# A change to a kernel

A Trainium2 kernel in raw Bass. Each change is traced through the code before it is run; then its result is given, and at the end why.

## The inputs

From the reference program:

~~~python
kernel_name = 'mk_prb_d2_jaxref_r8_1b3f9f'
~~~

The reference program's inputs, by name, type and shape:

~~~text
L0_attn_seq: float32 [4, 256, 256]
L0_attn_w_norm: float32 [256]
L0_attn_w_qkv: float32 [256, 6144]
L0_attn_w_out: float32 [2048, 256]
L0_attn_pm: float32 [2, 32, 16, 64]
L0_ffn_weight: float32 [256, 256]
L0_ffn_bias: float32 [256]
L0_ffn_ln_gamma: float32 [256]
L0_ffn_ln_beta: float32 [256]
L1_attn_w_qkv: float32 [2560, 256]
L1_attn_w_o: float32 [256, 2048]
L1_ffn_w_fc: float32 [1024, 256]
L1_ffn_w_proj: float32 [256, 1024]
~~~

## The kernel

This version passes the check below. Parts that the changes do not touch are left out, as marked.

~~~python
from contextlib import ExitStack
import numpy as np
import concourse.bass as bass
from concourse import mybir
F32 = mybir.dt.float32
F32R = mybir.dt.float32r
BF16 = mybir.dt.bfloat16
ALU = mybir.AluOpType
ACT = mybir.ActivationFunctionType
AX = mybir.AxisListType
P = 128
B, SEQ, DIM = 4, 256, 256
KC = DIM // P
H, DH = 32, 64
# ... lines 15 to 18 left out
FF = 4 * DIM
# ... lines 20 to 25 left out
ITS = B * HKV
UNITS = 6
N_UNITS = ITS * UNITS
C_ID, C_MASK, C_EVEN, C_ONE, C_QC = (P * i for i in range(5))
C_QS, C_KC, C_KS, C_ALL = (C_QC + SEQ * i for i in range(1, 5))
def constants():
    c = np.zeros((P, C_ALL), np.float32)
    c[:, C_ID:C_ID + P] = np.eye(P)
    c[:, C_MASK:C_MASK + P] = np.where(np.arange(P)[None] > np.arange(P)[:, None], MASKED, 0.0)
    c[0:2 * H:2, C_EVEN:C_EVEN + P] = 1.0
    c[2 * H, C_EVEN:C_EVEN + P] = 1.0
    c[:, C_ONE:C_ONE + P] = 1.0
    inv = (1.0 / np.float32(THETA) ** (np.arange(0, DH, 2, dtype=np.float32) / np.float32(DH))).astype(np.float32)
    ang = np.arange(SEQ, dtype=np.float32)[None] * np.tile(inv, P // inv.size)[:, None]
    sign = np.where(np.arange(P) % DH < DH // 2, np.float32(-1), np.float32(1))[:, None]
    cos, sin = np.cos(ang).astype(np.float32), np.sin(ang).astype(np.float32) * sign
    c[:, C_QC:C_QC + SEQ] = cos * np.float32(DH ** -0.5)
    c[:, C_QS:C_QS + SEQ] = sin * np.float32(DH ** -0.5)
    c[:, C_KC:C_KC + SEQ] = cos
    c[:, C_KS:C_KS + SEQ] = sin
# ... lines 46 to 49 left out
def build(nc, seq, w_qkv0, w_out0, pm, w_ffn0, bias0, w_qkv1, w_o1, w_fc, w_proj, vec, const, out):
    with ExitStack() as ctx:
        def sb(name, shape, dt=F32):
            return ctx.enter_context(nc.sbuf_tensor(name, shape, dt))
        def sem(name):
            return ctx.enter_context(nc.semaphore(name))
        bank = [ctx.enter_context(nc.psum_tensor(f"bank{i}", [P, 512], F32)) for i in range(8)]
        cst = sb("cst", [P, C_ALL])
        ident = cst[:, C_ID:C_ID + P]
        ident_b = sb("ident_b", [P, P], BF16)
        mask_b = sb("mask_b", [P, 4, P], BF16)
        x = sb("x", [P, B, 2, DIM])
# ... lines 62 to 67 left out
        vecs = sb("vecs", [P, 3, KC])
        neg_half = sb("neg_half", [P, 2, 8])
        wsum = sb("wsum", [P, 4])
        wscale = sb("wscale", [P, 4])
        winv = sb("winv", [P, 4])
# ... lines 73 to 79 left out
        def at(name, offset, shape, dt=F32):
            ends[0] = max(ends[0], offset + 4 * int(np.prod(shape[1:])))
            return nc.alloc_sbuf_tensor_at(name, shape, dt, offset=base + offset)
        K = 1024
        y0 = at("y0", 0, [P, B, 2, DIM])
        qkvT = [at(f"qkvT_{w}", 20 * K * i, [P, KC, QKV1], F32R) for i, w in enumerate(("hi", "lo"))]
        xT = [at(f"xT_{w}", 40 * K + 8 * K * i, [P, KC, B * SEQ], F32R) for i, w in enumerate(("hi", "lo"))]
        fcT = at("fcT", 56 * K, [P, KC, FF], F32R)
        projT = at("projT", 64 * K, [P, FF // P, DIM], F32R)
        woT = [at(f"woT_{w}", 72 * K + 16 * K * i, [P, HC, DIM], F32R) for i, w in enumerate(("hi", "lo"))]
        nat_qkv = at("nat_qkv", 20 * K, [P, KC, QKV1])
        nat_fc = at("nat_fc", 56 * K, [P, KC, FF])
        nat_proj = at("nat_proj", 64 * K, [P, FF // P, DIM])
        nat_o = at("nat_o", 88 * K, [P, HC, DIM])
        wq0T = at("wq0T", 104 * K, [P, HC, DIM])
        wout0 = at("wout0", 120 * K, [P, HC, DIM])
        y1 = at("y1", 104 * K, [P, B, 2, DIM])
        ffn_h = [at(f"ffn_h{t}", k * K, [P, FF]) for t, k in enumerate((112, 116, 128, 132, 104, 108, 112, 116))]
        oT = [[at(f"oT{i}_{w}", k * K + 4 * K * j, [P, 4, SEQ], F32R) for j, w in enumerate(("hi", "lo"))]
              for i, k in enumerate((148, 64))]
        qT = [at(f"qT{i}", 120 * K + 8 * K * i, [P, HG, SEQ], F32R) for i in range(2)]
        raw = at("raw", 136 * K, [P, 2, 512])
        hT = [[at(f"hT{i}_{w}", 140 * K + 8 * K * i + 4 * K * j, [P, FF // P, P], F32R) for j, w in enumerate(("hi", "lo"))]
              for i in range(2)]
        prob = [at(f"prob{i}", 56 * K + 2 * K * i, [P, 512]) for i in range(3)]
        probT = [at(f"probT_{w}", k * K, [P, 4, 512], F32R) for w, k in (("hi", 104), ("lo", 112))]
        yT_full = at("yT_full", 156 * K, [P, B, 512])
        split = [at(f"split_{w}", 156 * K + 4 * K * i, [P, 2, 2, SEQ], F32R) for i, w in enumerate(("hi", "lo"))]
        rope_a = at("rope_a", 164 * K, [P, 2, 512])
        rope_b = at("rope_b", 168 * K, [P, 2, 512])
        kT = [at(f"kT{i}", k * K, [P, HKV, 2, SEQ], F32R) for i, k in enumerate((172, 140))]
        turned = at("turned", 180 * K, [P, 2, 512])
        v = [at(f"v{i}", 188 * K + 4 * DH * 33 * i, [P, 33 * DH], F32R) for i in range(2)]
        blk_k = at("blk_k", 140 * K, [P, HC * 68])
        blk_v = at("blk_v", 140 * K + 4 * 68 * HC, [P, HC * 68])
        small = at("small", 149 * K, [P, 4, 2 * H * B])
        m0 = at("m0", 153 * K, [2 * H + 1, DIM])
        gT = at("gT", 154 * K, [2 * H, DIM])
        g0 = at("g0", 155 * K, [P, KC, 2 * H])
        xrT = at("xrT", 172 * K, [P, KC, B * P])
        probT0 = at("probT0", 176 * K, [2 * H + 1, B * P])
        nat_ffn0 = at("nat_ffn0", 178 * K, [P, KC, DIM])
        ffn0T = at("ffn0T", 178 * K, [P, KC, DIM], F32R)
        pmT = at("pmT", 184 * K, [P, 2, 2, HC])
# ... lines 124 to 129 stand in the diff
        ld_wq0 = [sem(f"ld_wq0_{i}") for i in range(WQ0_PIECES)]
        ld_wout = [sem(f"ld_wout_{i}") for i in range(WQ0_PIECES)]
        ld_qkv = [sem(f"ld_qkv_{i}") for i in range(3)]
        s_dve = sem("s_dve")
        yT_in, full_done, x_hi, xr_done = sem("yT_in"), sem("full_done"), sem("x_hi"), sem("xr_done")
        w_hi, w_lo = sem("w_hi"), sem("w_lo")
        root_in, root_out = sem("root_in"), sem("root_out")
        const_done = sem("const_done")
# ... lines 138 to 144 stand in the diff
        gT_done, g_T = sem("gT_done"), sem("g_T")
        g_full, g_done, m_full, m_done = sem("g_full"), sem("g_done"), sem("m_full"), sem("m_done")
        s0_full, s0_out = sem("s0_full"), sem("s0_out")
        e_in, e_out, prob0, p0_T, p0_done = sem("e_in"), sem("e_out"), sem("prob0"), sem("p0_T"), sem("p0_done")
        o0_full, o0_added = sem("o0_full"), sem("o0_added")
        y1_T, y1_hi, y1_lo = sem("y1_T"), sem("y1_hi"), sem("y1_lo")
        f_fac, f_fc, f_gelu, f_norm, f_y, f_T, f_hi, f_lo, f_out, f_add = (
            sem("f_" + n) for n in ("fac", "fc", "gelu", "norm", "y", "T", "hi", "lo", "out", "add"))
        full = {6: sem("full6"), 7: sem("full7")}
        out_full, out_added = sem("out_full"), sem("out_added")
        v_zero = sem("v_zero")
        raw_done, rope_done, split_done = sem("raw_done"), sem("rope_done"), sem("split_done")
        turn_landed = [sem(f"turn_landed{i}") for i in range(2)]
        placed = [sem(f"placed{i}") for i in range(2)]
        s_full, s_max, s_exp, t_full, t_hi, t_lo, pv_done = (sem(n) for n in
                                                             ("s_full", "s_max", "s_exp", "t_full", "t_hi", "t_lo", "pv_done"))
        v_hi, v_done, rs_done, s_norm, o_hi, o_done = sem("v_hi"), sem("v_done"), sem("rs_done"), sem("s_norm"), sem("o_hi"), sem("o_done")
        stored = sem("stored")
        block = ctx.enter_context(nc.Block())
        BANK_O, BANK_OUT = 4, 5
        BANKS_S = (0, 1, 7)
# ... lines 166 to 169 left out
        def fills_at(it, u):
# ... lines 171 to 175 left out
            if u == 4 and g == 1 and b + 1 < B:
                return [("k", b + 1)]
            if u == 4 and g == 2 and b + 1 < B:
# ... lines 179 to 189 left out
        PLACE = {f: (BANK_OF[n], BANK_OF[:n].count(BANK_OF[n])) for n, f in enumerate(FILL)}
# ... lines 191 to 198 left out
        def filled_by(engine, f):
            b, n = PLACE[f]
            engine.wait_ge(full[b], n + 1)
            return bank[b]
# ... lines 203 to 210 left out
        def unit_columns(u):
            c, heads, h, _ = unit_heads(u)
# ... lines 213 to 216 left out
        def score_bank(n):
            return bank[BANKS_S[n % 3]]
        def group_at(n):
            it, u = n // UNITS, n % UNITS
            if u not in GROUP_AT:
                return None
            back, i = GROUP_AT[u]
            return (it + back, i) if 0 <= it + back < ITS else None
        def group_place(it, i):
            c, j = unit_heads(GROUPS[i][0])[0], 2 * (i // 2)
            return [w[:, j:j + 2, P * c:P * c + P] for w in oT[it % 2]]
        def group_bank():
            return bank[BANK_O][:, 0:2 * P].rearrange("p (j q) -> p j q", q=P)
        def v_blocks(par):
            return v[par][:, 0:32 * DH].rearrange("p (g c w z d) -> p g c w z d", g=HKV, c=2, w=2, z=2)
        def hidden_bank(half):
            return bank[7 if half else 4]
        def unit_places(n):
            what, j = W_UNITS[n]
            if what == "qkvT":
                return [w[:, :, 256 * j:256 * j + 256] for w in (nat_qkv, *qkvT)]
            return [w[:, 2 * j:2 * j + 2, :] for w in (nat_o, *woT)]
        def y1_bank(b):
            return bank[(7, 4, 5, 6)[b]]
        def out0_bank(b):
# ... lines 242 to 248 stand in the diff
                own = slice(piece * i, piece * i + piece)
# ... lines 250 to 260 stand in the diff
            sp.dma_start(cst[:, C_QC:C_ALL], const[:, C_QC:C_ALL]).then_inc(ld["rope"], 16)
            sp.dma_start(nat_qkv[:, :, 1024:2048], w_qkv1[:, :, 1024:2048]).then_inc(ld_qkv[2], 16)
            sp.dma_start(nat_o[:, :, :], w_o1).then_inc(ld["o"], 16)
            rows = out.rearrange("b (p e) d -> p b e d", e=2)
            def turn_halves(n):
                sp.wait_ge(raw_done, n + 1)
                if n >= 2:
                    sp.wait_ge(rope_done, rotated(n - 2))
                d = DH // 2
                for at_row in range(0, P, DH):
                    lower, upper = slice(at_row, at_row + d), slice(at_row + d, at_row + DH)
                    sp.dma_start(turned[lower, n % 2, :], raw[upper, n % 2, :]).then_inc(turn_landed[n % 2], 16)
                    sp.dma_start(turned[upper, n % 2, :], raw[lower, n % 2, :]).then_inc(turn_landed[n % 2], 16)
            def place_heads(n):
                what, *which = BLOCKS[n]
                sp.wait_ge(split_done, n + 1)
                if what == "q":
                    it, half = which
                    if it == 1:
                        sp.wait_ge(f_T, 2 * 4)
                    if it >= 2:
                        sp.wait_ge(s_full, (it - 2) * UNITS + 3 * half + 3)
                else:
                    b = which[0]
                    if b >= 2:
                        sp.wait_ge(s_full, (b - 1) * HKV * UNITS)
                for w in range(2):
                    for s in range(2):
                        src = split[s][DH * w:DH * w + DH, n % 2, :, :].bitcast(F32)
                        if what == "q":
                            sp.dma_start(qT[it % 2][DH * s:DH * s + DH, 4 * half + w:4 * half + 4:2, :].bitcast(F32), src).then_inc(placed[n % 2], 16)
                        else:
                            for z in range(2):
                                sp.dma_start(kT[b % 2][DH * z:DH * z + DH, w:HKV:2, s, :].bitcast(F32), src).then_inc(placed[n % 2], 16)
            turn_halves(0)
            for n in range(len(BLOCKS)):
                if n + 1 < len(BLOCKS):
                    turn_halves(n + 1)
                place_heads(n)
                if BLOCKS[n][0] == "q" and BLOCKS[n][2] == 1 and BLOCKS[n][1] in (7, 11, 15):
                    b = BLOCKS[n][1] // HKV - 1
                    sp.wait_ge(out_added, b + 1)
                    sp.dma_start(rows[:, b, :, :], x[:, b, :, :]).then_inc(stored, 16)
            sp.wait_ge(out_added, B)
            sp.dma_start(rows[:, B - 1, :, :], x[:, B - 1, :, :]).then_inc(stored, 16)
            sp.wait_ge(stored, 16 * B)
        @block.scalar
        def _(act):
            act.dma_start(vecs[:, :, :], vec).then_inc(ld["vec"], 16)
# ... lines 310 to 317 stand in the diff
            act.wait_ge(g_full, 1)
            nc.scalar.activation(gT[:, :], bank[6][0:2 * H, 0:DIM], ACT.Copy).then_inc(gT_done, 1)
            act.wait_ge(ld["vec"], 16)
            def turned_x(b):
                return bank[b][:, :].rearrange("p (k t) -> p k t", k=KC)
            def keys_x(b):
                act.wait_ge(yT_in, b + 1)
                for k in range(KC):
                    ins = nc.scalar.activation(xrT[:, k, P * b:P * b + P], turned_x(b)[:, k, P:2 * P], ACT.Identity,
                                               scale=vecs[:, 2, k:k + 1])
                ins.then_inc(xr_done, 1)
            def whole_x(b):
                for k in range(KC):
                    ins = nc.scalar.activation(yT_full[:, b, 256 * k:256 * k + 256], turned_x(b)[:, k, :], ACT.Identity,
                                               bias=vecs[:, 1, k:k + 1], scale=vecs[:, 0, k:k + 1])
                ins.then_inc(full_done, 1)
            keys_x(0)
            keys_x(1)
            act.wait_ge(g_T, 1)
# ... lines 337 to 352 stand in the diff
            def weight_hi(n):
                what, j = W_UNITS[n]
                if what == "woT":
                    act.wait_ge(ld["o"], 16)
                else:
                    act.wait_ge(ld_qkv[0 if j >= 8 else 1 + j // 4], 16)
                nat, hi, _ = unit_places(n)
                nc.scalar.activation(hi, nat, ACT.Copy).then_inc(w_hi, 1)
            def weights_hi(first, end):
                for n in range(first, end):
                    weight_hi(n)
            def normal1(b):
                act.wait_ge(nb_done, b + 1)
                for t in (2 * b, 2 * b + 1):
                    ins = nc.scalar.activation(y1[:, b, t % 2, :], x[:, b, t % 2, :], ACT.Identity, bias=tok[:, 3, t:t + 1],
                                               scale=tok[:, 0, t:t + 1])
                ins.then_inc(y1_done, 1)
            def tokens_hi(b):
                act.wait_ge(y1_T, b + 1)
                ps = y1_bank(b)[:, :].rearrange("p (k e t) -> p k t e", k=KC, e=2)
                for k in range(KC):
                    ins = nc.scalar.activation(xT[0][:, k, SEQ * b:SEQ * b + SEQ].rearrange("p (t e) -> p t e", e=2),
                                               ps[:, k, :, :], ACT.Copy)
                ins.then_inc(y1_hi, 1)
            def empty(fills):
                for f in fills:
                    if f[0] != "v":
# ... lines 380 to 383 left out
                        nc.scalar.activation(raw[:, n % 2, :], ps[:, :], ACT.Copy).then_inc(raw_done, 1)
            def gelu(t):
# ... lines 386 to 388 left out
                for half in range(2):
                    ins = nc.scalar.activation(ffn_h[t][:, 512 * half:512 * half + 512],
                                               bank[2 * (t % 2) + half][:, :], ACT.Gelu, scale=ffac[:, t, 0:1])
                ins.then_inc(f_gelu, 1)
            def hidden_hi(t, half):
                if 0 <= t < TILES:
                    act.wait_ge(f_T, 2 * t + half + 1)
                    nc.scalar.activation(hT[t % 2][0][:, 4 * half:4 * half + 4, :],
                                         hidden_bank(half)[:, :].rearrange("p (k n) -> p k n", k=4),
                                         ACT.Copy).then_inc(f_hi, 1)
            def probs(n):
                it, u = n // UNITS, n % UNITS
                act.wait_ge(s_max, n + 1)
                _, heads, _, wide = unit_heads(u)
# ... lines 403 to 408 left out
            def probs_T(n):
# ... lines 410 to 412 left out
                nc.scalar.activation(probT[0][:, n % 4, :], bank[2 + n % 2][:, :], ACT.Copy).then_inc(t_hi, 1)
            def heads_hi(it, i):
                act.wait_ge(pv_done, it * 4 + i + 1)
                nc.scalar.activation(group_place(it, i)[0], group_bank(), ACT.Copy).then_inc(o_hi, 1)
# ... lines 417 to 431 left out
            for step in range(STEPS):
# ... lines 433 to 436 left out
                if step < B - 1:
                    tokens_hi(step + 1)
                empty(FILLS_IN.get(step, ()))
                if step < B - 2:
                    normal1(step + 2)
                if step == 1:
                    sign(2, nat_proj[:, :, :], projT[:, :, :], tern_proj)
                if step == TILES - 1:
                    nc.scalar.activation(table_use[:, 0:1], table_use[:, 1:2], ACT.Exp)
                if step == WCOL_STEP:
                    act.wait_ge(wcol_full, 1)
                    nc.scalar.activation(wcol[:, :], bank[6][:, 0:DIM], ACT.Copy).then_inc(wcol_done, 1)
# ... lines 449 to 457 left out
        def _(pool):
# ... lines 459 to 464 left out
                own = v[par][:, :].rearrange("p (n d) -> p n d", d=DH)[:, 0:33:2, :]
                pool.memset(own.bitcast(F32), 0.0).then_inc(v_zero, 1)
            pool.wait_ge(zeroed, 3)
            def root(a, n):
                pool.wait_ge(root_in, n)
                pool.tensor_tensor(a, a, neg_half[:, 0:a.shape[1], 0:a.shape[2]], ALU.pow).then_inc(root_out, 1)
            def own(ins, n):
                ins.then_inc(rope_done, 1)
                pool.wait_ge(rope_done, n)
            root(tok[:, 0:1, :], 1)
            root(tok[:, 4:5, :], 2)
            def weight_lo(n):
                pool.wait_ge(w_hi, n + 1)
                nat, hi, lo = unit_places(n)
                pool.tensor_tensor(lo, nat, hi.bitcast(F32), ALU.subtract).then_inc(w_lo, 1)
            def weights_lo(first, end):
                for n in range(first, end):
                    weight_lo(n)
            def batch_root(b):
                own = slice(2 * b, 2 * b + 2)
# ... lines 485 to 490 stand in the diff
                pool.tensor_tensor(xT[1][:, :, at], yT_full[:, b, :].rearrange("p (k t) -> p k t", k=KC),
                                   xT[0][:, :, at].bitcast(F32), ALU.subtract).then_inc(lo0_done, 1)
            weights_lo(0, 2)
            batch_root(0)
            weights_lo(2, 3)
            batch_root(1)
            batch_root(2)
            made = [0]
            def own_done(ins):
                made[0] += 1
                own(ins, made[0])
            def rope_products(n):
                at = C_KC if BLOCKS[n][0] == "k" else C_QC
                cos, sin = (cst[:, a:a + SEQ].rearrange("p (j t) -> p j t", j=1).to_broadcast([P, 2, SEQ]) for a in (at, at + SEQ))
                whole, half, a, z = (t[:, n % 2, :].rearrange("p (j t) -> p j t", j=2) for t in (raw, turned, rope_a, rope_b))
                pool.wait_ge(raw_done, n + 1)
                pool.tensor_tensor(a, whole, cos, ALU.mult)
                pool.wait_ge(turn_landed[n % 2], 64 * (n // 2 + 1))
                own_done(pool.tensor_tensor(z, half, sin, ALU.mult))
            def rope_sums(n):
# ... lines 511 to 514 left out
                pool.tensor_tensor(hi, a, z, ALU.add)
                own_done(pool.tensor_tensor(a, a, z, ALU.add))
                pool.tensor_tensor(lo, a, hi.bitcast(F32), ALU.subtract).then_inc(split_done, 1)
            def tile_root(t):
                root(ffac[:, t:t + 1, 1:2], t + B + 3)
            def mean_part(t):
# ... lines 521 to 523 left out
                pool.tensor_tensor(mcol[:, :], wcol[:, :], ffac[:, t, 4:5].to_broadcast([P, DIM]), ALU.mult).then_inc(mean_made, 1)
                pool.wait_ge(mean_made, t + 1)
                part = x[:, t // 2, t % 2, :]
                pool.tensor_tensor(part, part, mcol[:, :], ALU.add).then_inc(f_mean, 1)
# ... lines 528 to 532 left out
            pool.wait_ge(ld["rope"], 16)
# ... lines 534 to 550 left out
            for n in range(4, len(BLOCKS)):
                rope_products(n)
                rope_sums(n)
                weights_lo(2 * n + 1, min(2 * n + 3, len(W_UNITS)))
                if n - 4 < TILES:
                    mean_part(n - 4)
        @block.vector
        def _(dve):
            count = [0]
            def link(ins):
                count[0] += 1
                ins.then_inc(s_dve, 1)
                dve.wait_ge(s_dve, count[0])
            def ask(dst, src, eps):
                dve.tensor_scalar(dst, src, eps, None, ALU.add).then_inc(root_in, 1)
            def layer_stats(tiles):
                for t in tiles:
                    ins = dve.bn_stats(stats[:, t, :], x[:, t // 2, t % 2, :])
                link(ins)
                for t in tiles:
                    ins = dve.bn_aggr(mv[:, t, :], stats[:, t, :])
# ... lines 572 to 577 stand in the diff
            dve.wait_ge(ld["pm"], 16)
            dve.wait_ge(blk_zero, 1)
            dve.wait_ge(zeroed, 1)
            for w, blk in enumerate((blk_k, blk_v)):
                own = blk[:, :].rearrange("p (c n) -> p c n", n=68)
                for s in range(2):
# ... lines 584 to 594 stand in the diff
            link(dve.tensor_scalar(ms, var, EPS_LN, None, ALU.add))
            link(dve.reciprocal(ms, ms))
            link(dve.tensor_tensor(ms, ms, var, ALU.mult))
            link(dve.tensor_scalar(c, ms, EPS_LN, None, ALU.add))
            link(dve.reciprocal(c, c))
            link(dve.tensor_scalar(ms, ms, EPS_RMS, None, ALU.add))
            dve.tensor_tensor(f1, ms, c, ALU.mult).then_inc(root_in, 1)
            dve.wait_ge(root_out, 1)
            for t in range(8):
                ins = dve.tensor_scalar(y0[:, t // 2, t % 2, :], x[:, t // 2, t % 2, :], mean[:, t:t + 1], rc[:, t:t + 1],
                                        ALU.subtract, ALU.mult)
                if t % 2:
# ... lines 607 to 624 stand in the diff
                at = slice(2 * H * b, 2 * H * b + 2 * H)
                ins = dve.tensor_scalar(small[:, 3, at], bank[6][:, at], f1[:, 2 * b + 1:2 * b + 2], DH ** -0.5, ALU.mult, ALU.mult)
            ins.then_inc(s0_out, 1)
            dve.wait_ge(s0_out, 1)
            pair = small[:, :, :].rearrange("p w (n j) -> p w n j", j=2)
            top = small[:, 2, 0:H * B]
            link(dve.tensor_tensor(top, pair[:, 3, :, 0], pair[:, 3, :, 1], ALU.max))
# ... lines 632 to 643 stand in the diff
                return dve.reciprocal(winv[:, n:n + 1], winv[:, n:n + 1])
            dve.wait_ge(sum_out, 2)
            link(weight_scale(1, bank[5][:, 1:2]))
            rounded(nat_fc[:, :, :], winv[:, 1:2])
            def add0(b):
                dve.wait_ge(o0_full, b + 1)
                dve.tensor_tensor(x[:, b, :, :], x[:, b, :, :], out0_bank(b)[:, :].rearrange("p (e n) -> p e n", e=2),
                                  ALU.add).then_inc(o0_added, 1)
            def stats1(b):
                dve.wait_ge(o0_added, b + 1)
                layer_stats((2 * b, 2 * b + 1))
                own = slice(2 * b, 2 * b + 2)
                link(dve.tensor_scalar(r[:, own], var[:, own], EPS_LN, None, ALU.add))
                link(dve.reciprocal(ms[:, own], r[:, own]))
                link(dve.tensor_tensor(ms[:, own], ms[:, own], var[:, own], ALU.mult))
                dve.tensor_scalar(tok[:, 3, own], mean[:, own], -1.0, None, ALU.mult)
                ask(c[:, own], ms[:, own], EPS_BIT)
            def hidden_scale(b):
                dve.wait_ge(root_out, b + 3)
                own = slice(2 * b, 2 * b + 2)
                link(dve.reciprocal(f1[:, own], ms[:, own]))
                link(dve.tensor_tensor(f1[:, own], f1[:, own], ms[:, own], ALU.mult))
                dve.scalar_tensor_tensor(ffac[:, own, 0], c[:, own], wscale[:, 1:2], f1[:, own], ALU.mult, ALU.mult).then_inc(f_fac, 1)
            def tokens_lo(b):
                dve.wait_ge(y1_hi, b + 1)
                ps = y1_bank(b)[:, :].rearrange("p (k e t) -> p k t e", k=KC, e=2)
                for k in range(KC):
                    at = slice(SEQ * b, SEQ * b + SEQ)
                    ins = dve.tensor_tensor(xT[1][:, k, at].rearrange("p (t e) -> p t e", e=2), ps[:, k, :, :],
                                            xT[0][:, k, at].bitcast(F32).rearrange("p (t e) -> p t e", e=2), ALU.subtract)
# ... lines 674 to 680 left out
            dve.wait_ge(sum_out, 3)
            weight_scale(2, bank[3][:, 0:1]).then_inc(scaled, 1)
            dve.wait_ge(scaled, 1)
            def hidden_stats(t):
                dve.wait_ge(f_gelu, t + 1)
                dve.bn_stats(fstat[:, t, 0:6], ffn_h[t][:, 0:512])
                link(dve.bn_stats(fstat[:, t, 6:12], ffn_h[t][:, 512:1024]))
                link(dve.bn_aggr(fmv[:, t, :], fstat[:, t, :]))
                fm, fv = fmv[:, t, 0:1], fmv[:, t, 1:2]
                ask(ffac[:, t, 1:2], fv, EPS_BIT)
                link(dve.reciprocal(ffac[:, t, 2:3], fv))
                link(dve.tensor_tensor(ffac[:, t, 2:3], ffac[:, t, 2:3], fv, ALU.mult))
            def hidden_factors(t):
                dve.wait_ge(root_out, t + B + 3)
                link(dve.tensor_scalar(ffac[:, t, 3:4], ffac[:, t, 1:2], ffac[:, t, 2:3], wscale[:, 2:3], ALU.mult, ALU.mult))
                dve.tensor_scalar(ffac[:, t, 4:5], ffac[:, t, 3:4], fmv[:, t, 0:1], -1.0, ALU.mult, ALU.mult).then_inc(f_norm, 1)
# ... lines 697 to 700 left out
            def ffn_add(t):
                dve.wait_ge(f_out, t + 1)
                part = x[:, t // 2, t % 2, :]
                dve.scalar_tensor_tensor(part, bank[5][:, 0:DIM], ffac[:, t, 3:4], part, ALU.mult, ALU.add).then_inc(f_add, 1)
# ... lines 705 to 716 left out
            def maxima(n):
                dve.wait_ge(s_full, n + 1)
                _, heads, _, _ = unit_heads(n % UNITS)
                dve.tensor_reduce(neg_max[n // UNITS % 2][:, unit_columns(n % UNITS)],
                                  score_bank(n)[:, :].rearrange("p (h k) -> p h k", h=heads),
                                  AX.X, ALU.max, negate=True).then_inc(s_max, 1)
            def normalise(n):
                dve.wait_ge(s_exp, n + 1)
                _, heads, _, wide = unit_heads(n % UNITS)
                own = unit_columns(n % UNITS)
                par = n // UNITS % 2
                dve.reciprocal(rsum[par][:, own], sums[par][:, own]).then_inc(rs_done, 1)
# ... lines 729 to 733 left out
                dve.tensor_tensor(a, e, share, ALU.mult).then_inc(s_norm, 1)
            def probs_lo(n):
                dve.wait_ge(t_hi, n + 1)
                hi, lo = (w[:, n % 4, :] for w in probT)
                dve.tensor_tensor(lo, bank[2 + n % 2][:, :], hi.bitcast(F32), ALU.subtract).then_inc(t_lo, 1)
# ... lines 739 to 742 left out
            def add_out(b):
# ... lines 744 to 746 left out
                dve.tensor_tensor(dst, dst, bank[BANK_OUT][:, :].rearrange("p (e n) -> p e n", e=2), ALU.add).then_inc(out_added, 1)
# ... lines 748 to 765 left out
            rounded(nat_proj[:, :, :], winv[:, 2:3])
            hidden_scale(1)
            for step in range(1, STEPS):
                t = step - 1
                if t < TILES:
                    hidden_stats(t)
                    hidden_lo(t, 0)
                    hidden_lo(t, 1)
                    hidden_factors(t)
                if step in (1, 2):
                    tokens_lo(step + 1)
                    hidden_scale(step + 1)
                if t >= 1:
                    ffn_add(t - 1)
                empty(FILLS_IN.get(step, ()))
                for n in SLOTS_AT.get(step, ()):
                    slot(n)
            for n in range(sum(map(len, SLOTS_AT.values())), N_UNITS + 3):
                slot(n)
            add_out(B - 1)
        @block.tensor
        def _(pe):
            def transposes(ps, blocks):
# ... lines 789 to 795 stand in the diff
                for c in range(4 * i, 4 * i + 4):
                    ins = pe.matmul(bank[6][0:2 * H, 0:DIM], blk_k[:, 64 * c:64 * c + 64], wq0T[:, c, :], start=c == 0, stop=c == HC - 1)
                if i == WQ0_PIECES - 1:
                    ins.then_inc(g_full, 1)
            def m_products(i):
                pe.wait_ge(ld_wout[i], 16)
                for c in range(4 * i, 4 * i + 4):
                    ins = pe.matmul(bank[7][0:2 * H, 0:DIM], blk_v[:, 64 * c:64 * c + 64], wout0[:, c, :], start=c == 0, stop=c == HC - 1)
                if i == WQ0_PIECES - 1:
                    ins.then_inc(m_full, 1)
            def sum_up(n, ps):
                if n == 2:
                    pe.wait_ge(proj_sum, 1)
# ... lines 809 to 828 stand in the diff
                for k in range(KC):
# ... lines 830 to 843 stand in the diff
                        for s in range(2):
                            col = SEQ * b + P * e
                            pe.matmul(out0_bank(b)[:, DIM * e:DIM * e + DIM], xT[s][:, k, col:col + P], ffn0T[:, k, :],
                                      start=e == 0 and k == 0 and s == 0, stop=False, skip_group_check=True)
            def attention_0(b):
                for e in range(2):
                    p = probT0[:, P * b:P * b + P] if e else cst[0:2 * H + 1, C_EVEN:C_EVEN + P]
                    ins = pe.matmul(out0_bank(b)[:, DIM * e:DIM * e + DIM], p, m0[:, :], start=False, stop=e == 1,
                                    skip_group_check=True)
                ins.then_inc(o0_full, 1)
            def turn_tokens(b):
                pe.wait_ge(y1_done, b + 1)
                if b == 1:
                    pe.wait_ge(p0_done, 1)
# ... lines 858 to 869 stand in the diff
            pe.wait_ge(ld["bias"], 16)
            attention_0(0)
            attention_0(1)
# ... lines 873 to 885 stand in the diff
                col = SEQ * (t // 2) + t % 2
                for half in range(2):
                    n = 0
                    for k in range(KC):
                        for s in range(2):
                            ins = pe.matmul(bank[2 * (t % 2) + half][:, :], xT[s][:, k, col:col + 2 * P - 1:2],
                                            fcT[:, k, 512 * half:512 * half + 512], start=n == 0, stop=n == 3)
                            n += 1
                ins.then_inc(f_fc, 1)
            def hidden_T(t, half):
                pe.wait_ge(f_gelu, t + 1)
                if t:
                    pe.wait_ge(f_lo, 2 * t + half - 1)
                else:
                    pe.wait_ge(y1_lo, 1 if half else 2)
                transposes(hidden_bank(half), [ffn_h[t][:, P * k:P * k + P] for k in range(4 * half, 4 * half + 4)]).then_inc(f_T, 1)
            def proj(t):
                pe.wait_ge(f_lo, 2 * t + 2)
                if t >= 1:
                    pe.wait_ge(f_add, t)
# ... lines 906 to 909 left out
                for k in range(FF // P):
                    for s in range(2):
                        ins = pe.matmul(bank[5][:, 0:DIM], hT[t % 2][s][:, k, :], projT[:, k, :],
# ... lines 913 to 915 left out
            def column_sums():
                emptied(pe, ("v", 0))
                pe.wait_ge(tern_proj, 1)
                pe.wait_ge(ones_done, 1)
                for c in range(FF // P):
                    ins = pe.matmul(bank[6][:, 0:DIM], ones_r[:, :], projT[:, c, :], start=c == 0, stop=c == FF // P - 1)
# ... lines 922 to 929 left out
            def project_heads(f, b, cols):
# ... lines 931 to 933 left out
                if f == ("k", 0):
                    pe.wait_ge(o0_added, B)
                if f == ("q", 0, 1):
                    pe.wait_ge(y1_lo, B)
                if f == ("q", 1, 0):
                    pe.wait_ge(wcol_done, 1)
                for j in range(2):
                    i = 0
                    for s, w in W:
                        for k in range(KC):
                            at = cols + P * j
                            ins = pe.matmul(bank[place][:, SEQ * j:SEQ * j + SEQ], qkvT[w][:, k, at:at + P],
                                            xT[s][:, k, SEQ * b:SEQ * b + SEQ], start=i == 0, stop=i == 5)
                            i += 1
                ins.then_inc(full[place], 1)
            def project_values(f, b):
# ... lines 950 to 953 left out
                for c in range(2):
                    i = 0
                    for s, w in W:
                        for k in range(KC):
                            at = SEQ * b + P * c
                            ins = pe.matmul(bank[place][:, 256 * c:256 * c + 256], xT[s][:, k, at:at + P],
# ... lines 960 to 962 left out
            def fill(fills):
                for f in fills:
# ... lines 965 to 967 left out
                    elif f[0] == "k":
# ... lines 969 to 971 left out
            def scores(n):
# ... lines 973 to 980 left out
                elif n == 0:
                    pe.wait_ge(f_gelu, TILES - 1)
                elif n == 2:
# ... lines 984 to 991 left out
                pe.matmul(diag, ident_b[:, :], mask_b[:, 0:heads, :], start=False, stop=True,
                          skip_group_check=True).then_inc(s_full, 1)
            def prob_T(n):
# ... lines 995 to 997 left out
                elif n == 0:
# ... lines 999 to 1001 left out
                transposes(bank[2 + n % 2], [prob[n % 3][:, P * j:P * j + P] for j in range(4)]).then_inc(t_full, 1)
# ... lines 1003 to 1024 left out
            def project_out(it, half):
# ... lines 1026 to 1034 left out
                for e in range(2):
                    for s, w in W:
                        for j in (2 * half, 2 * half + 1):
                            first = g == 0 and half == 0 and e == 0 and (s, w) == (0, 0) and j == 0
                            final = g == HKV - 1 and half == 1 and e == 1 and (s, w) == (0, 1) and j == 3
                            ins = pe.matmul(bank[BANK_OUT][:, DIM * e:DIM * e + DIM], oT[it % 2][s][:, j, e:e + 2 * P - 1:2],
# ... lines 1041 to 1055 left out
            pe.wait_ge(const_done, 1)
            for step in range(STEPS):
# ... lines 1058 to 1061 left out
                if step < TILES:
                    fc(step)
                if step < B - 1:
# ... lines 1065 to 1078 left out
def laid_out(name, a):
# ... lines 1080 to 1085 left out
    if name == "L0_attn_pm":
        w, _, p, d = a.shape
        return a.reshape(w, HC, 2, p, d).transpose(2, 4, 3, 0, 1).reshape(P, p, w, HC)
    return a
def kernel(**inputs):
# ... lines 1091 to 1098 left out
    arrays["vec_dram"] = np.ascontiguousarray(np.stack([np.asarray(inputs[n]).reshape(KC, P) for n in _VECS]).transpose(2, 0, 1))
    args.append(nc.dram_tensor("vec_dram", (P, len(_VECS), KC), F32, kind="ExternalInput").ap())
    arrays["const_dram"] = constants()
    args.append(nc.dram_tensor("const_dram", (P, C_ALL), F32, kind="ExternalInput").ap())
    args.append(nc.dram_tensor("out_0_dram", (B, SEQ, DIM), F32, kind="ExternalOutput").ap())
# ... lines 1104 to 1106 left out
~~~

## The check

Each version is built for the chip and then run in the instruction-level simulator with its race detector on. The run must end, and the outputs must be finite and agree with the reference within bounds. A version can fail by a data race, a semaphore race, a deadlock, NaN or inf, wrong values, a read of memory that it has not written, or a refusal by the build. The simulator fills memory that was never written with NaN and refuses most reads of bytes that still belong to an earlier tile. The race detector takes semaphore waits and drains, with what follows from them, as order. Queue order serves between TensorE's matmuls and transposes, except in the row-tile case below; on another engine it does not order a compute instruction's write after an earlier compute instruction's read, whatever the distance. It also counts as data races, when nothing orders them, two engines on one PSUM bank and 32-partition quadrant, reads included; two matmuls from different row tiles of one tiling mode into one bank and quadrant; and two Pool instructions in which different Q7 cores both read or both write the same 16 partitions, the cores being counted from each operand's start partition. A wait on an engine's compute instruction covers its earlier compute instructions. Most reads of SBUF or PSUM bytes last written under another tensor's name are refused, padding included.

## Change 1, to the kernel above

~~~diff
--- before.py
+++ after.py
@@ -124,6 +124,7 @@
         ones_r = at("ones_r", 185 * K, [P, P], F32R)
         wcol = at("wcol", 186 * K, [P, DIM])
         mcol = at("mcol", 187 * K, [P, DIM])
+        idle_in = at("idle_in", 164 * K, [P, 512], BF16)
         abs_out = at("abs_out", 164 * K, [P, FF // P * DIM])
         assert base + ends[0] <= nc.sbuf_usable_end, (base, ends[0], nc.sbuf_usable_end)
         ld = {n: sem("ld_" + n) for n in ("x", "cst", "vec", "bias", "pm", "ffn0", "o", "fc", "proj", "rope")}
@@ -138,7 +139,7 @@
         y0_done, y1_done = sem("y0_done"), sem("y1_done")
         sum_in, sum_out, proj_sum, scaled = sem("sum_in"), sem("sum_out"), sem("proj_sum"), sem("scaled")
         tern0, tern_fc, tern_proj = sem("tern0"), sem("tern_fc"), sem("tern_proj")
-        lo0_done = sem("lo0_done")
+        lo0_done, idle_ready = sem("lo0_done"), sem("idle_ready")
         tern_in, nb_done, ones_done, wcol_full, wcol_done, f_mean, mean_made = (
             sem(n) for n in ("tern_in", "nb_done", "ones_done", "wcol_full", "wcol_done", "f_mean", "mean_made"))
         zeroed, blk_zero, blk_done = sem("zeroed"), sem("blk_zero"), sem("blk_done")
@@ -242,7 +243,6 @@
             return bank[(0, 1, 5, 6)[b]]
         @block.sync
         def _(sp):
-            sp.dma_start(cst[:, 0:C_QC], const[:, 0:C_QC]).then_inc(ld["cst"], 16)
             sp.dma_start(pmT[:, :, :, :], pm[:, 0:2, :, :]).then_inc(ld["pm"], 16)
             piece = HC // WQ0_PIECES
             for i in range(WQ0_PIECES):
@@ -250,11 +250,12 @@
                 sp.dma_start(wq0T[:, own, :], w_qkv0[:, own, :]).then_inc(ld_wq0[i], 16)
                 if i == 0:
                     sp.dma_start(x[:, :, :, :], seq.rearrange("b (p e) d -> p b e d", e=2)).then_inc(ld["x"], 16)
+                    sp.dma_start(cst[:, 0:C_QC], const[:, 0:C_QC]).then_inc(ld["cst"], 16)
             sp.dma_start(nat_ffn0[:, :, :], w_ffn0).then_inc(ld["ffn0"], 16)
+            sp.dma_start(nat_fc[:, :, :], w_fc).then_inc(ld["fc"], 16)
             for i in range(WQ0_PIECES):
                 own = slice(piece * i, piece * i + piece)
                 sp.dma_start(wout0[:, own, :], w_out0[:, own, :]).then_inc(ld_wout[i], 16)
-            sp.dma_start(nat_fc[:, :, :], w_fc).then_inc(ld["fc"], 16)
             sp.dma_start(nat_proj[:, :, :], w_proj).then_inc(ld["proj"], 16)
             for i, own in enumerate((slice(2048, QKV1), slice(0, 1024))):
                 sp.dma_start(nat_qkv[:, :, own], w_qkv1[:, :, own]).then_inc(ld_qkv[i], 16)
@@ -310,8 +311,6 @@
             act.dma_start(m0[2 * H:2 * H + 1, :], bias0.rearrange("(a n) -> a n", a=1)).then_inc(ld["bias"], 16)
             act.wait_ge(blk_done, 1)
             nc.scalar.activation(table_use[:, 0:1], table_use[:, 1:2], ACT.Exp)
-            act.wait_ge(ld["cst"], 16)
-            nc.scalar.activation(ones_r[:, :], cst[:, C_ONE:C_ONE + P], ACT.Copy).then_inc(ones_done, 1)
             def sign(n, w, out, done):
                 act.wait_ge(tern_in, n + 1)
                 nc.scalar.activation(out, w, ACT.Sign, bias=neg_magic[:, 0:1]).then_inc(done, 1)
@@ -337,16 +336,20 @@
             nc.scalar.activation(g0[:, :, :], bank[4][:, 0:P].rearrange("p (k n) -> p k n", k=KC), ACT.Copy).then_inc(g_done, 1)
             keys_x(2)
             keys_x(3)
-            for b in range(B):
-                whole_x(b)
-            sign(0, nat_ffn0[:, :, :], ffn0T[:, :, :], tern0)
+            whole_x(0)
+            whole_x(1)
+            whole_x(2)
             act.wait_ge(e_in, 1)
             nc.scalar.activation(small[:, 1, :], small[:, 0, :], ACT.Exp).then_inc(e_out, 1)
+            whole_x(3)
+            sign(0, nat_ffn0[:, :, :], ffn0T[:, :, :], tern0)
+            act.wait_ge(ld["cst"], 16)
+            nc.scalar.activation(ones_r[:, :], cst[:, C_ONE:C_ONE + P], ACT.Copy).then_inc(ones_done, 1)
             act.wait_ge(p0_T, 1)
             nc.scalar.activation(probT0[0:2 * H, :], bank[4][0:2 * H, :], ACT.Copy).then_inc(p0_done, 1)
-            sign(1, nat_fc[:, :, :], fcT[:, :, :], tern_fc)
             act.wait_ge(m_full, 1)
             nc.scalar.activation(m0[0:2 * H, :], bank[7][0:2 * H, 0:DIM], ACT.Copy).then_inc(m_done, 1)
+            sign(1, nat_fc[:, :, :], fcT[:, :, :], tern_fc)
             act.wait_ge(ld["proj"], 16)
             nc.scalar.activation(abs_out[:, :], nat_proj[:, :, :].rearrange("p c n -> p (c n)"), ACT.Abs,
                                  accum_out=wsum[:, 2:3]).then_inc(proj_sum, 1)
@@ -485,6 +488,11 @@
                 root(tok[:, 0:2, own], b + 3)
                 pool.wait_ge(root_out, b + 3)
                 pool.tensor_tensor(tok[:, 3, own], tok[:, 3, own], tok[:, 0, own], ALU.mult).then_inc(nb_done, 1)
+            pool.wait_ge(ld["cst"], 16)
+            pool.tensor_copy(ident_b[:, :], ident)
+            for j in range(4):
+                ins = pool.tensor_copy(mask_b[:, j, :], cst[:, C_MASK:C_MASK + P])
+            ins.then_inc(const_done, 1)
             for b in range(B):
                 pool.wait_ge(x_hi, b + 1)
                 at = slice(SEQ * b, SEQ * b + SEQ)
@@ -572,6 +580,7 @@
                 link(ins)
             r, c, ms, rc, f1 = (tok[:, i, :] for i in (0, 1, 2, 0, 4))
             mean, var = mv[:, :, 0], mv[:, :, 1]
+            dve.memset(idle_in[:, :], 0.0).then_inc(idle_ready, 1)
             dve.memset(blk_k[:, :], 0.0).then_inc(blk_zero, 1)
             dve.memset(table_use[:, 1:2], 0.0)
             dve.memset(neg_magic[:, :], -MAGIC)
@@ -584,11 +593,6 @@
                     rows = slice(DH * s, DH * s + DH)
                     ins = dve.tensor_copy(own[rows, :, 2 * s:2 * s + 2], pmT[rows, :, w, :].rearrange("p j c -> p c j"))
             ins.then_inc(blk_done, 1)
-            dve.wait_ge(ld["cst"], 16)
-            dve.tensor_copy(ident_b[:, :], ident)
-            for j in range(4):
-                ins = dve.tensor_copy(mask_b[:, j, :], cst[:, C_MASK:C_MASK + P])
-            ins.then_inc(const_done, 1)
             dve.wait_ge(ld["x"], 16)
             layer_stats(range(8))
             dve.tensor_scalar(rc, var, 1.0 + EPS_LN, EPS_LN * EPS_LN, ALU.mult, ALU.add).then_inc(root_in, 1)
@@ -607,18 +611,10 @@
                     ins.then_inc(y0_done, 1)
             dve.wait_ge(ld["ffn0"], 16)
             dve.tensor_reduce(wsum[:, 0:1], nat_ffn0[:, :, :], AX.XY, ALU.add, apply_absolute_value=True).then_inc(sum_in, 1)
+            dve.wait_ge(ld["fc"], 16)
+            dve.tensor_reduce(wsum[:, 1:2], nat_fc[:, :, :], AX.XY, ALU.add, apply_absolute_value=True).then_inc(sum_in, 1)
             def rounded(w, inverse):
                 dve.tensor_scalar(w, w, inverse, MAGIC, ALU.mult, ALU.add).then_inc(tern_in, 1)
-            dve.wait_ge(sum_out, 1)
-            link(dve.tensor_scalar(winv[:, 0:1], bank[5][:, 0:1], 1.0 / (DIM * DIM), 1e-5, ALU.mult, ALU.add))
-            link(dve.reciprocal(winv[:, 0:1], winv[:, 0:1]))
-            rounded(nat_ffn0[:, :, :], winv[:, 0:1])
-            for b in range(B):
-                dve.wait_ge(full_done, b + 1)
-                dve.tensor_copy(xT[0][:, :, SEQ * b:SEQ * b + SEQ],
-                                yT_full[:, b, :].rearrange("p (k t) -> p k t", k=KC)).then_inc(x_hi, 1)
-            dve.wait_ge(ld["fc"], 16)
-            dve.tensor_reduce(wsum[:, 1:2], nat_fc[:, :, :], AX.XY, ALU.add, apply_absolute_value=True).then_inc(sum_in, 1)
             dve.wait_ge(s0_full, 1)
             dve.wait_ge(root_out, 2)
             for b in range(B):
@@ -632,12 +628,23 @@
             for j in range(2):
                 ins = dve.tensor_tensor(pair[:, 0, :, j], pair[:, 3, :, j], top, ALU.subtract)
             ins.then_inc(e_in, 1)
+            def high_part(b):
+                dve.wait_ge(full_done, b + 1)
+                dve.tensor_copy(xT[0][:, :, SEQ * b:SEQ * b + SEQ],
+                                yT_full[:, b, :].rearrange("p (k t) -> p k t", k=KC)).then_inc(x_hi, 1)
+            dve.wait_ge(sum_out, 1)
+            link(dve.tensor_scalar(winv[:, 0:1], bank[5][:, 0:1], 1.0 / (DIM * DIM), 1e-5, ALU.mult, ALU.add))
+            link(dve.reciprocal(winv[:, 0:1], winv[:, 0:1]))
+            rounded(nat_ffn0[:, :, :], winv[:, 0:1])
+            high_part(0)
             dve.wait_ge(e_out, 1)
             link(dve.tensor_tensor(top, pair[:, 1, :, 0], pair[:, 1, :, 1], ALU.add))
             link(dve.reciprocal(top, top))
             for j in range(2):
                 ins = dve.tensor_tensor(pair[:, 3, :, j], pair[:, 1, :, j], top, ALU.mult)
             ins.then_inc(prob0, 1)
+            for b in range(1, B):
+                high_part(b)
             def weight_scale(n, ps):
                 link(dve.tensor_scalar(wscale[:, n:n + 1], ps, 1.0 / (DIM * FF), None, ALU.mult))
                 link(dve.tensor_scalar(winv[:, n:n + 1], wscale[:, n:n + 1], EPS_BIT, None, ALU.add))
@@ -789,7 +796,6 @@
                 for j, a in enumerate(blocks):
                     ins = pe.transpose(ps[:, P * j:P * j + P], a, ident)
                 return ins
-            pe.wait_ge(ld["cst"], 16)
             ones = cst[:, C_ONE:C_ONE + P]
             def g_products(i):
                 pe.wait_ge(ld_wq0[i], 16)
@@ -809,20 +815,25 @@
                 else:
                     pe.wait_ge(sum_in, n + 1)
                 pe.matmul(ps, ones, wsum[:, n:n + 1], start=True, stop=True).then_inc(sum_out, 1)
+            def keep_busy(b, count):
+                for _ in range(count):
+                    pe.matmul(bank[b][:, :], idle_in[:, 0:P], idle_in[:, :], start=True, stop=True)
+            pe.wait_ge(idle_ready, 1)
+            keep_busy(5, 14)
             pe.wait_ge(blk_done, 1)
             for i in range(WQ0_PIECES):
                 g_products(i)
-            m_products(0)
             for b in range(B):
                 pe.wait_ge(y0_done, b + 1)
+                if b == 0:
+                    pe.wait_ge(ld["cst"], 16)
                 transposes(bank[b], [y0[:, b, e, P * k:P * k + P] for k in range(KC) for e in range(2)]).then_inc(yT_in, 1)
                 if b == 1:
                     pe.wait_ge(gT_done, 1)
                     for k in range(KC):
                         ins = pe.transpose(bank[4][:, 2 * H * k:2 * H * k + 2 * H], gT[:, P * k:P * k + P], cst[0:2 * H, C_ID:C_ID + 2 * H])
                     ins.then_inc(g_T, 1)
-            m_products(1)
-            sum_up(0, bank[5][:, 0:1])
+            m_products(0)
             pe.wait_ge(g_done, 1)
             for b in range(B):
                 pe.wait_ge(xr_done, b + 1)
@@ -830,14 +841,16 @@
                     ins = pe.matmul(bank[6][:, 2 * H * b:2 * H * b + 2 * H], xrT[:, k, P * b:P * b + P], g0[:, k, :],
                                     start=k == 0, stop=k == KC - 1)
             ins.then_inc(s0_full, 1)
+            sum_up(0, bank[5][:, 0:1])
+            sum_up(1, bank[5][:, 1:2])
+            m_products(1)
             m_products(2)
-            sum_up(1, bank[5][:, 1:2])
             def ffn_0(b):
                 if b == 0:
                     pe.wait_ge(tern0, 1)
                     pe.wait_ge(full_done, B)
                 if b == 2:
-                    pe.wait_ge(tern_fc, 1)
+                    pe.wait_ge(tern_in, 2)
                 pe.wait_ge(lo0_done, b + 1)
                 for e in range(2):
                     for k in range(KC):
@@ -858,12 +871,12 @@
                 if b == 3:
                     emptied(pe, ("q", 0, 0))
                 transposes(y1_bank(b), [y1[:, b, e, P * k:P * k + P] for k in range(KC) for e in range(2)]).then_inc(y1_T, 1)
-            ffn_0(0)
             pe.wait_ge(prob0, 1)
             for b in range(B):
                 ins = pe.transpose(bank[4][0:2 * H, P * b:P * b + P], small[:, 3, 2 * H * b:2 * H * b + 2 * H], ident)
             ins.then_inc(p0_T, 1)
             m_products(3)
+            ffn_0(0)
             ffn_0(1)
             pe.wait_ge(p0_done, 1)
             pe.wait_ge(m_done, 1)
@@ -873,13 +886,16 @@
             ffn_0(2)
             attention_0(2)
             sum_up(2, bank[3][:, 0:1])
+            keep_busy(4, 8)
             turn_tokens(0)
             ffn_0(3)
             attention_0(3)
             def fc(t):
                 if t >= 2:
                     pe.wait_ge(f_gelu, t - 1)
-                elif t == 1:
+                elif t == 0:
+                    pe.wait_ge(tern_fc, 1)
+                else:
                     pe.wait_ge(scaled, 1)
                 if t % 2 == 0:
                     pe.wait_ge(y1_lo, t // 2 + 1)
~~~

### Trace

**1. The diff in order.**
- SBUF: new `idle_in`, [P,512] BF16 at 164K. It shares its start with `abs_out` and `rope_a`.
- New semaphore `idle_ready`.
- SP: the `cst` load moves behind `x`, and `nat_fc` moves ahead of the `wout0` pieces.
- ACT: `ones_r` is made later, `whole_x(3)` and `sign(0)` follow the Exp, and `sign(1)` follows the `m0` copy.
- Pool: now makes `ident_b` and `mask_b`, and increments `const_done`.
- DVE: new memset of `idle_in`. The constants are removed together with `wait_ge(ld["cst"], 16)`. The `wsum[:, 1:2]` reduce moves up. The bank 5 read, `rounded(nat_ffn0)` and the high parts move behind `e_in`.
- PE: the `cst` wait moves. `keep_busy(5, 14)` and `keep_busy(4, 8)` are new. `m_products`, `sum_up(0)` and `sum_up(1)` are reordered. `ffn_0(2)` waits on `tern_in`, and `fc(0)` on `tern_fc`.

**2. Constants.** Does any reader of `cst` lose its wait? PE's first use of `ident` is in the transposes for b = 0, directly after `pe.wait_ge(ld["cst"], 16)`. `g_products` and the idle matmuls read only `blk_k`, `wq0T` and `idle_in`. `ones` is first used in `sum_up(0)`, later on the same queue. ACT waits on `ld["cst"]` before writing `ones_r`, and Pool waits before its copies. DVE reads no `cst` in its printed lines after the removed block. Pool's copies go SBUF to SBUF, which is legal, and `pe.wait_ge(const_done, 1)` precedes the step loop. Those copies all start at partition 0, so each core keeps to its own 16 partitions.

**3. First idle burst.** `dve.memset(idle_in...)` increments `idle_ready`, and PE waits for 1. The stationary operand is 128 columns and the moving operand 512, both bf16, with a 512-column fp32 output: one bank, legal. Bank 5 has no earlier reader. `yT_full` covers 156K to 164K and ends where `idle_in` starts (164K to 165K). This burst is sound.

**4. Cycle check.**
- DVE: both sums, `s0_full`, `e_in`, `sum_out` 1, `high_part(0)`, `e_out`, `prob0`, `high_part(1..3)`, `sum_out` 2.
- ACT: `whole_x(0..2)`, `e_in`, `e_out`, `whole_x(3)`, `sign(0)` (needs `tern_in` 1), `ones_r`, `p0_T`, `m_full`, `sign(1)`.
- PE: `s0_full`, `sum_up(0)`, `sum_up(1)`, m pieces 1 and 2, `prob0`, `p0_T`, m piece 3, `ffn_0(0)`.

`high_part(0)` needs `full_done` 1, which ACT gives before it waits on `e_in`. `tern_in` 1 needs `sum_out` 1. The printed lines show no cycle.

**5. Bank 5, the two sums.** `sum_up(0)` writes `bank[5][:, 0:1]` and `sum_up(1)` writes `bank[5][:, 1:2]`, so both touch one bank and all quadrants. DVE reads column 0 by `link(dve.tensor_scalar(winv[:, 0:1], bank[5][:, 0:1], ...))`. What keeps `sum_up(1)` away from that read?

In the old order DVE read column 0, and only afterwards reduced `nat_fc` and raised `sum_in` to 2. PE's `pe.wait_ge(sum_in, n + 1)` with n = 1 therefore came after the read.

In the new order DVE raises `sum_in` to 1 and then to 2 before `dve.wait_ge(s0_full, 1)`. The bank 5 read comes much later, after `e_in`. PE issues `sum_up(0)` (`sum_in` >= 1, `sum_out` becomes 1), then at once `sum_up(1)` (`sum_in` >= 2, already met, `sum_out` becomes 2). DVE's wait before the read is `dve.wait_ge(sum_out, 1)`. That orders it behind the first matmul only.

**6. Does another wait order them?** Besides `sum_out` 1, DVE's waits on other engines between the `nat_fc` reduce and the read are `s0_full` and `root_out` 2. `s0_full` is incremented by matmuls that precede both sums on PE. `sum_out` 2 is waited on only later, in front of `weight_scale(1, ...)`. In the other direction, PE waits on nothing from DVE between `sum_up(0)` and `sum_up(1)` except `sum_in` 2. So the matmul write to bank 5 and the DVE read of bank 5 have no order either way. The Trainium skill's PSUM page makes a TensorE write and a VectorE read in one bank and 32-partition quadrant a collision even at disjoint columns. Column 0 against column 1 is therefore no defence.

**7. Is `sum_out` itself ambiguous?** Both increments come from PE matmuls, which complete in order, so the wait for 1 is met by the first. This is not a semaphore race.

**8. Changed waits in `ffn_0` and `fc`.** `out0_bank(2)` is bank 5. `tern_in` 2 comes from `rounded(nat_fc)`, after DVE's `winv[:, 1:2]` work has read bank 5, so that overwrite is closed. `fc(0)` reads `fcT`, written by `sign(1)`, and waits on `tern_fc` 1. `ffn_0(0)` uses bank 0, last read by `whole_x(0)`, and `full_done` B covers that.

**9. Second idle burst.** `keep_busy(4, 8)` follows `sum_up(2, ...)`, which waits on `proj_sum`. That semaphore is incremented by the activation writing `abs_out`, [P, 2048] F32 at 164K to 172K. The 1 KiB of `idle_in` has then been overwritten under another name, and nothing printed writes `idle_in` again. All eight matmuls read bytes last written as `abs_out`, which is refused on every schedule. Bank 4 itself is free: ACT's copy of it ended before `p0_done`, which PE has waited for.

**10. Correction on rank.** Step 9 could be taken for the first fault because it is certain. The missing order of step 5 is equally independent of timing for a detector that counts only waits and drains. It is met earlier: `prob0`, and hence `ffn_0(0)` and everything after it, depends on DVE having passed the bank 5 read. The burst into bank 4 comes well after that.

**11. Weighing.** Two faults stand: the unordered PE write and DVE read in bank 5, and the later stale read of `idle_in` under `abs_out`. The first is reached before the second on every schedule. The forecast is a data race on PSUM bank 5, with the refused read as the alternative if race reports are held back to the end of the run.

Verdict before the run: it fails with a data race (chance of passing: 2 in 100).

### Result

The version failed with a data race.

~~~text
PsumBankConflict: PSUM bank conflict (core 0): DVE READ(bank5) and the earlier PE WRITE(bank5) both use PSUM bank 5, partitions 0-31, and nothing orders them: the earlier instruction is PE instruction #62 and engine DVE is only synchronized with PE instructions through #61.
Prior Instruction I-3606 :  PE Matmult wait:S[sum_in]>=2 out=[dt.float32@bank5_set+1:[[512, 128], [1, 1]]] in=[dt.float32@wsum_set+1:[[4, 128], [1, 1]], dt.float32@cst_set+384:[[1536, 128], [1, 128]]] start_tensor_calc=True stop_tensor_calc=True tile_size=(128, 128) tile_position=(0, 0)  update:S[sum_out]++1
Current Instruction I-2196 : DVE TensorScalarPtr wait:S[sum_out]>=1 out=[dt.float32@winv_set:[[4, 128], [1, 1]]] in=[dt.float32@bank5_set:[[512, 128], [1, 1]], 0.0000152587890625, 0.00001] op0=AluOpType.mult reverse0=False op1=AluOpType.add reverse1=False apply_transpose=False is_tensor_scalar_addr=False is_scalar_tensor_tensor=False is_tensor_tensor_scan=False negate_second_output=False  update:S[s_dve]++1
~~~

## Trying a fix

Step 5 found it: I-3606, PE #62, is `sum_up(1)`, while DVE's I-2196 waits only for `sum_out` 1, covering #61, `sum_up(0)`. The earlier DVE wait must count both sums. Step 9's stale read also needs a cure: bytes at 180K, free until `turned`, keep `idle_in` intact.

~~~diff
--- before.py
+++ after.py
@@ -125,5 +125,5 @@
         wcol = at("wcol", 186 * K, [P, DIM])
         mcol = at("mcol", 187 * K, [P, DIM])
-        idle_in = at("idle_in", 164 * K, [P, 512], BF16)
+        idle_in = at("idle_in", 180 * K, [P, 512], BF16)
         abs_out = at("abs_out", 164 * K, [P, FF // P * DIM])
         assert base + ends[0] <= nc.sbuf_usable_end, (base, ends[0], nc.sbuf_usable_end)
@@ -633,5 +633,5 @@
                 dve.tensor_copy(xT[0][:, :, SEQ * b:SEQ * b + SEQ],
                                 yT_full[:, b, :].rearrange("p (k t) -> p k t", k=KC)).then_inc(x_hi, 1)
-            dve.wait_ge(sum_out, 1)
+            dve.wait_ge(sum_out, 2)
             link(dve.tensor_scalar(winv[:, 0:1], bank[5][:, 0:1], 1.0 / (DIM * DIM), 1e-5, ALU.mult, ALU.add))
             link(dve.reciprocal(winv[:, 0:1], winv[:, 0:1]))
~~~

`sum_up(1)` needs only `sum_in` 2, raised before DVE waits, so `sum_out` 2 adds no cycle and puts both bank 5 writes before the read. `idle_in` now spans 180K to 181K, between `nat_ffn0` and `pmT`. `turned` overwrites it only after `raw_done`, which follows PE projections behind the second burst. The peak offset is unchanged. The left-out lines and another ordering fault hidden by the early stop remain the risk. Chance of passing: 84 in 100.

The patched version passed the check.

The run passes with both edits, but tested neither alone; the patched version was not run on a chip. The new wait cures the bank 5 race. Its price is that DVE's read, and the DVE work behind it, now wait for `sum_up(1)` too. The move lets the second burst read bytes that still belong to `idle_in`, and both bursts stay. That `raw_done` follows the projections rests partly on left-out lines in ACT's `empty`.

## Why change 1 failed

The Trainium skill's PSUM page gives the rule: two engines may not use one bank and 32-partition quadrant at once, even in different columns. Before the change DVE read column 0 first and only afterwards raised `sum_in` for `nat_fc`, which held `sum_up(1)` back. On a chip an overlap would raise `PSUM_COLLISION` and could return wrong data; the DVE work in between makes the matmul likely to be finished, but no wait guarantees it.

The trace in hindsight. The forecast of the trace was right. Step 5 decided it, and step 6 closed the other orders. Step 5 says more than the code shows where it calls `sum_in` >= 2 "already met" and has `sum_up(1)` follow "at once": nothing PE waits for before `sum_up(1)` follows the `nat_fc` reduce, so PE may still have to wait there. The missing order does not depend on that.

Step 9's second fault was not reached in the failing run, so no message confirms it. Its arithmetic holds: `abs_out` is 2048 fp32, 8 KiB from 164K, and covers the old place of `idle_in` before `keep_busy(4, 8)`. The patched version does not have it, because `idle_in` now lies at 180K. There it shares bytes with `turned`, which SP's DMAs write in `turn_halves`. Step 10's ranking agrees with the report.

To carry over. When a producer's increments are moved ahead of a consumer's read, check whether a later matmul into the same PSUM bank was held back only by the old position. Every write by another engine to the same bank and 32-partition quadrant, even to other columns, must be ordered before the read or after it. A wait on a count that one engine's compute instructions raise orders, of that engine's compute writes, only those that it counts and those before them; any other of its writes needs an order of its own.
